# Graph attention aggregation, per-node feed-forward block and gated class head

A Trainium2 kernel in raw Bass, and a series of changes to it. Each change is traced through the code, then its result is given.

The kernel first walks 196 chunks of 128 edges and stores each aggregated chunk in the scratch tensor `agg_d`, using the ring `agg_ring` and, for the last `NL` chunks, the ring `agg_last`. It then corrects rows at chunk boundaries through `o_first`, `o_last` and `fix_rows`. A second phase walks 392 node tiles in pairs: SP loads `x_ring`, the pool engine gathers aggregated rows into `g_ring`, the scalar engine forms row statistics, PE does the matmuls, and the vector engine forms `y_ring` and the output. Every stage runs a fixed number of tiles behind the load (`L_BASE` to `L_OUT`), and `turns` gives this phase `b` equal to 0, 1 and 2, the last being the drain. Only counted semaphores order the engines, with each ring slot reused after a wait on its reader's or its store's count.

## The inputs

The reference program's inputs, by name, type and shape:

~~~text
x: float32 [50000, 768]
src: int32 [25000]
dst: int32 [25000]
L0_gnn_W: float32 [64, 64]
L0_gnn_attn_l: float32 [1, 12, 64]
L0_gnn_attn_r: float32 [1, 12, 64]
L0_gnn_W_res: float32 [64, 64]
L0_ffn_moe0_W1: float32 [768, 96]
L0_ffn_moe0_b1: float32 [96]
L0_ffn_moe0_W2: float32 [96, 768]
L0_ffn_moe0_b2: float32 [768]
L0_ffn_A1_W: float32 [5, 768, 96]
L0_ffn_A1_b: float32 [5, 96]
L0_ffn_A2_W: float32 [5, 96, 768]
L0_ffn_A2_b: float32 [5, 768]
L0_ffn_G_W: float32 [6, 768, 2]
L0_ffn_mids: int32 [64]
~~~

## The kernel

This version passes the check below. Parts that the changes do not touch are left out, as marked.

~~~python
import numpy as np
import concourse.bass as bass
from concourse import mybir
from contextlib import ExitStack
N_NODES = 50000
N_EDGES = 25000
D = 768
HEADS = 12
DH = D // HEADS
HID = 96
NCLS = 6
NEXP = 5
P = 128
NC = D // P
HC = P // DH
PAIR = 2
U = 196
XR = 14
GR = 7
NT = -(-N_NODES // (P * U)) * U
NQ = NT // PAIR
NP = NT * P
G = 7
BODY = 2 * G
EC = -(-N_EDGES // (P * BODY)) * BODY
NG = EC // G
NB = EC // BODY
EP = EC * P
HG = G * HEADS
EH = EC // 2
FTW = P + HC
PAD_NODE = NP - 1
NO_ROW = 1 << 20
BIG = 1e30
EPS = 1e-5
N_MEMSETS = 10
SLOPE = 0.2
AR = 2
LR = 5
NL = 10
L_NORM = 8
L_TR = 9
L_FT = 10
L_DT = 20
L_MSG = 20
L_SUM = 21
L_AGG = 22
NBLK = 3
BLK = 4 * P
L_BASE = 3
L_RES = 4
L_Y = 5
L_SQ = 6
L_N2 = 9
L_T2 = 10
L_UP = 12
L_DOWN = 14
L_OUT = 15
L_XT = 3
L_ST = 20
GT0 = [[0, 1, 0, 0, 1, 0], [0, 1, 0, 0, 0, 1], [0, 0, 1, 0, 1, 0],
       [0, 0, 1, 0, 0, 1], [0, 0, 0, 1, 1, 0], [0, 0, 0, 1, 0, 1]]
PAIRS = [[(j - 1, k - 1) for j in range(1, 6) for k in range(1, 6) if j != k and g[j] and g[k]] for g in GT0]
def turns(eng, n, drain):
    yield 0
    yield 1
    if n > 2:
        with eng.Fori(2, n) as b:
            yield b
    for b in range(drain):
        yield n + b
def settle(eng):
    eng.nop(nofuse=True)
def exists(t, n):
    return not isinstance(t, int) or 0 <= t < n
def at_least(eng, sem, value):
    if not isinstance(value, int) or value > 0:
        eng.wait_ge(sem, value)
def gnn_ffn_kernel(nc, x, x_cols, edges, dst_next, dst_prev, dst_ends, chunk_base, sel_heads,
                   eye, w_gnn, w_gnn_bd, w_res_bd, attn, w1, b1, w2, b2, a1w, a1b, a2w, a2b, gw, out):
    f32 = mybir.dt.float32
    f32r = mybir.dt.float32r
    i32 = mybir.dt.int32
    ALU = mybir.AluOpType
    ACT = mybir.ActivationFunctionType
    AX = mybir.AxisListType
    ds = bass.ds
    with ExitStack() as ctx:
        def sb(name, shape, dt=f32):
            return ctx.enter_context(nc.sbuf_tensor(name, shape, dt))
        def sem(name):
            return ctx.enter_context(nc.semaphore(name))
        agg_d = nc.dram_tensor("agg_scratch", [EP, D], f32).ap()
        tab_d = nc.dram_tensor("tab_scratch", [HG, NG, 4], f32).ap()
        row_d = nc.dram_tensor("row_scratch", [NP, 1], i32).ap()
        cls_d = nc.dram_tensor("cls_scratch", [NCLS, D], f32).ap()
        arena = sb("arena", [P, 37288])
        def part(lo, *shape, rows=P):
            size = 1
            for s in shape:
                size *= s
            flat = arena[0:rows, lo:lo + size]
            if len(shape) == 2:
                return flat.rearrange("p (a b) -> p a b", b=shape[1])
            if len(shape) == 3:
                return flat.rearrange("p (a b c) -> p a b c", b=shape[1], c=shape[2])
            return flat
# ... lines 108 to 112 left out
        agg_ring = part(35752, AR, D)
        agg_last = part(6912, LR, D)
        x_ring = part(0, XR, D)
        xt_ring = part(10752, GR, D)
# ... lines 117 to 197 left out
        mv1 = sb("mv1", [P, XR // PAIR, 3])
        s_st = sb("s_st", [P, XR // PAIR, PAIR])
        q_st = sb("q_st", [P, XR // PAIR, 4])
        ve_n = sb("ve_n", [P, XR // PAIR, 4])
# ... lines 202 to 210 left out
        ps = ctx.enter_context(nc.psum_tensor("ps", [P, 8, 512], f32))
        def sums(b, co):
            return sum2_ps if isinstance(b, int) and co > EC - L_SUM + L_FT and (EC - 1 - co) % 2 == 1 else sum_ps
        def twice(b, co):
            return 1 if isinstance(b, int) and co > EC - L_SUM + L_FT + 1 else 0
        def agg_row(b, co, v):
            if isinstance(b, int) and co >= EC - NL:
                return agg_last[:, (co - EC + NL) % LR, :]
            return agg_ring[:, v % AR, :]
        def landed(b, co, v):
            if isinstance(b, int) and co >= EC - NL:
                return d_agl[(co - EC + NL) % LR]
            return d_agg[v % AR]
        def pair(n):
            return ps[:, 2 * n:2 * n + 2, :].rearrange("p a b -> p (a b)")[:, 0:D]
# ... lines 226 to 285 left out
        s_eo = sem("s_eo")
        d_agl = [sem(f"d_agl{u}") for u in range(LR)]
        d_agg = [sem(f"d_agg{u}") for u in range(AR)]
        d_tab = sem("d_tab")
        l_tab = sem("l_tab")
# ... lines 291 to 313 left out
        s_ven = sem("s_ven")
        s_rn = sem("s_rn")
        s_base = sem("s_base")
        s_res = sem("s_res")
        s_z1 = sem("s_z1")
        s_y = sem("s_y")
        s_sq2 = sem("s_sq2")
        s_n2 = sem("s_n2")
        s_tp2 = sem("s_tp2")
# ... lines 323 to 343 left out
        x_v = x.rearrange("(q p k) c -> q p k c", p=P, k=PAIR)
        out_v = out.rearrange("(q p k) c -> q p k c", p=P, k=PAIR)
        row_v = row_d.rearrange("(q p k) c -> q p (k c)", p=P, k=PAIR)
        agg_v = agg_d.rearrange("(c p) d -> c p d", p=P)
        tail_v = agg_d.rearrange("(i c e) d -> c i e d", i=2, e=P)
        NCONST = 10
        VW = 2 * HEADS + 2
        OFF = 2 * HEADS
        block = ctx.enter_context(nc.Block())
        @block.sync
        def _(sp):
            sp.dma_start(ident[:], eye).then_inc(l_const, 16)
            sp.dma_start(w_dup[:, 0:DH], w_gnn).then_inc(l_const, 16)
            sp.dma_start(w_dup[:, DH:P], w_gnn).then_inc(l_const, 16)
            sp.dma_start(attn_sb[:], attn).then_inc(l_const, 16)
            sp.dma_start(wgv[:, :, 0:P], w_gnn_bd[:, None, :].to_broadcast([P, NC, P])).then_inc(l_const, 16)
            sp.dma_start(wr_bd[:], w_res_bd).then_inc(l_const, 16)
            sp.dma_start(w1_sb, w1.rearrange("(c p) h -> p c h", p=P)).then_inc(l_const, 16)
            sp.dma_start(b1_sb[:], b1.rearrange("(p a) -> p a", a=1)).then_inc(l_const, 16)
            sp.dma_start(w2_sb[0:HID, :], w2).then_inc(l_const, 16)
            sp.dma_start(w2_sb[HID:HID + 1, :], b2.rearrange("(a c) -> a c", a=1)).then_inc(l_const, 16)
            sp.dma_start(gw_sb[:], gw.rearrange("(c p) g -> p c g", p=P)).then_inc(l_cls, 16)
            sp.dma_start(a1b_sb[:], a1b).then_inc(l_cls, 16)
            sp.dma_start(cb_sb[:], chunk_base).then_inc(l_fix, 16)
            sp.wait_ge(s_rowinit, 1)
            sp.dma_start(row_d.rearrange("(p n) o -> p (n o)", p=P), row_init).then_inc(d_rowinit, 16)
            for b in turns(sp, NB, 2):
                for i in range(BODY):
                    co_ = BODY * b + i - L_AGG
                    if exists(co_, EC):
                        v = (i - L_AGG) % AR
                        sp.wait_ge(s_eo, co_ + 1)
                        sp.dma_start(agg_v[ds(co_, 1)].rearrange("a p d -> p (a d)"), agg_row(b, co_, v))\
                            .then_inc(landed(b, co_, v), 16)
                    if isinstance(b, int) and co_ == EC - 12:
                        sp.wait_ge(s_ecol, EC)
                        sp.wait_ge(s_tr, NBLK * EC)
                        sp.wait_ge(s_ag, 2 * EC)
                        sp.dma_start(row_i, dst_ends.rearrange("(o n) e -> o n e", o=1).to_broadcast([P, 2, EC]))\
                            .then_inc(l_fix, 16)
                        sp.dma_start(sel_sb, sel_heads).then_inc(l_fix, 16)
            sp.wait_ge(d_scat_first, 16 * G)
            sp.wait_ge(d_scat[0], 16 * (EC // 2 - G))
            sp.wait_ge(d_scat[1], 16 * (EC // 2))
            for b in turns(sp, NT // U, 1):
                for u in range(U):
                    t = b * U + u
                    if u % PAIR == 0 and exists(t, NT):
                        v = u % XR
                        j = v // PAIR
                        n = U // XR * b + u // XR
                        q = b * (U // PAIR) + u // PAIR
                        if isinstance(t, int) and t == (XR - LR) // PAIR * PAIR:
                            for w in range(LR):
                                sp.wait_ge(d_agl[w], 16 * (NL // LR))
                        at_least(sp, s_y, t - XR + PAIR)
                        settle(sp)
                        sp.dma_start(x_ring[:, v:v + PAIR, :], x_v[ds(q, 1)].rearrange("q p k c -> p (q k) c"))\
                            .then_inc(d_x[j], 16)
                        at_least(sp, d_g[(u - XR) % GR], 16 * (U // GR * b + (u - XR) // GR + 1))
                        settle(sp)
                        at_least(sp, d_g[(u - XR + 1) % GR], 16 * (U // GR * b + (u - XR + 1) // GR + 1))
                        settle(sp)
                        sp.dma_start(nrow[:, v:v + PAIR], row_v[ds(q, 1)].rearrange("q p k -> p (q k)"))\
                            .then_inc(d_x[j], 16)
                    tx = t - L_XT
                    if exists(tx, NT):
# ... lines 411 to 415 left out
                    if isinstance(t, int) and t == NT + 10:
                        sp.wait_ge(s_y, NT)
                        sp.dma_start(a1_sb, a1w.rearrange("(c p) a h -> p c a h", p=P)).then_inc(l_cls, 16)
                        sp.dma_start(a2_sb[0:HID, :, :], a2w).then_inc(l_cls, 16)
# ... lines 420 to 431 left out
            sp.wait_ge(d_clsx, 16)
            sp.wait_ge(s_y, NT)
            sp.dma_start(co[:, 0, :], cls_d).then_inc(l_clsx, 16)
            for u in range(XR // PAIR):
# ... lines 436 to 440 left out
        def _(pool):
# ... lines 442 to 487 left out
            for u in range(AR):
                pool.wait_ge(d_agg[u], 16 * ((EC - NL) // AR))
            for u in range(LR):
                pool.wait_ge(d_agl[u], 16 * (NL // LR))
            pool.wait_ge(s_idx, 1)
            for n in range(2):
                pool.indirect_dma_start(o_first[:, n, :], None, agg_d,
                                        bass.IndirectOffsetOnAxis(idx_i[:, n:n + 1], 0)).then_inc(d_first, 16)
            pool.wait_ge(d_first, 32)
            pool.wait_ge(s_cte, 1)
            pool.tensor_tensor(o_first.rearrange("p n (h d) -> p n h d", h=HEADS),
                               o_first.rearrange("p n (h d) -> p n h d", h=HEADS),
                               coef_t[:, :, 2, :][:, :, :, None].to_broadcast([EH, 2, HEADS, DH]), ALU.mult)\
                .then_inc(s_ofirst, 1)
            for n in range(2):
                pool.wait_ge(s_frow, n + 1)
                pool.indirect_dma_start(agg_d, bass.IndirectOffsetOnAxis(idx_i[:, n:n + 1], 0),
                                        fix_rows[:, n, :], None).then_inc(d_fix, 16)
            for b in turns(pool, NT // U, 1):
                for u in range(U):
                    t = b * U + u
                    tb_ = t - L_BASE
                    if exists(tb_, NT):
                        v = (u - L_BASE) % XR
                        w = (v // PAIR + 1) % (XR // PAIR)
                        g = (u - L_BASE) % GR
                        pool.wait_ge(s_rn, b * (U // PAIR) + (u - L_BASE) // PAIR + 1)
                        at_least(pool, s_z1, tb_ - GR + 1)
                        settle(pool)
                        pool.tensor_scalar(g_ring[:, g, :].rearrange("p (c f) -> p c f", f=P),
                                           csr_neg[:, None, :].to_broadcast([P, NC, P]),
                                           mv1[:, w, 2 * (v % PAIR):2 * (v % PAIR) + 1], r_n[:, w, v % PAIR:v % PAIR + 1],
                                           ALU.mult, ALU.mult).then_inc(s_base, 1)
                    ty = t - L_N2
                    if exists(ty, NT):
                        v = (u - L_N2) % XR
                        w = (v // PAIR + 4) % (XR // PAIR)
                        k = v % PAIR
                        pool.wait_ge(s_rn, b * (U // PAIR) + (u - L_N2) // PAIR + 4)
                        at_least(pool, s_tp2, ty - 1)
                        settle(pool)
                        pool.tensor_scalar(n2[:, v % 2, :], y_ring[:, v, :], nm_n[:, w, k:k + 1],
                                           r_n[:, w, PAIR + k:PAIR + k + 1], ALU.add, ALU.mult).then_inc(s_n2, 1)
                    if exists(tb_, NT):
                        v = (u - L_BASE) % XR
                        g = (u - L_BASE) % GR
                        pool.wait_ge(d_x[v // PAIR], 32 * (U // XR * b + (u - L_BASE) // XR + 1))
                        pool.wait_ge(s_base, tb_ + 1)
                        if isinstance(b, int) and tb_ == 0:
                            pool.wait_ge(d_fix, 32)
                        settle(pool)
                        pool.indirect_dma_start(g_ring[:, g, :], None, agg_d,
                                                bass.IndirectOffsetOnAxis(nrow[:, v:v + 1], 0),
                                                bounds_check=EP - 1, oob_is_err=False).then_inc(d_g[g], 16)
                    q = b * (U // PAIR) + u // PAIR
                    if u % PAIR == 0 and exists(q - 1, NQ + 3):
                        w = u // PAIR % (XR // PAIR)
                        pool.wait_ge(s_ven, q)
                        settle(pool)
                        pool.tensor_tensor(r_n[:, w, :], ve_n[:, w, :], half[:, 0:4], ALU.pow).then_inc(s_rn, 1)
        @block.scalar
        def _(act):
            act.dma_start(e_all[:], edges).then_inc(l_edges, 16)
            act.dma_start(dstp, dst_prev).then_inc(l_edges, 16)
            act.dma_start(dstn, dst_next).then_inc(l_edges, 16)
            for b in turns(act, NB, 2):
                for i in range(BODY):
                    c = BODY * b + i
                    cn = c - L_NORM
                    if exists(cn, EC):
                        v = (i - L_NORM) % BODY
                        w, k = v // G, v % G
                        act.wait_ge(s_nm, 2 * b + (i - L_NORM) // G + 1)
                        nc.scalar.activation(xs_ring[:, v, :], xs_ring[:, v, :], ACT.Identity,
                                             bias=nm_a[:, w, k:k + 1], scale=r_a[:, w, 2 * k:2 * k + 1])\
                            .then_inc(s_norm, 1)
                    gx = 2 * b + (i - 18) // G
                    if (i - 18) % G == 0 and exists(gx, NG):
                        act.wait_ge(s_z, gx + 1)
                        nc.scalar.activation(w_row[:], f_row[:], ACT.Exp).then_inc(s_exp, 1)
                    ct = c - L_TR
                    if exists(ct, EC):
                        v = (i - L_TR) % 2
                        at_least(act, s_ft, ct - 1)
                        at_least(act, s_sc, ct - 1)
                        for k in range(NBLK):
                            act.wait_ge(s_tr, NBLK * ct + k + 1)
                            nc.scalar.activation(both_t[:, v, k * BLK:(k + 1) * BLK], ps[:, k, :], ACT.Copy).then_inc(s_etr, 1)
                    cf = c - L_FT
# ... lines 577 to 591 left out
            nc.scalar.activation(gap, gap, ACT.Exp).then_inc(s_gexp, 1)
            for u in range(AR):
                act.wait_ge(d_agg[u], 16 * ((EC - NL) // AR))
            for u in range(LR):
                act.wait_ge(d_agl[u], 16 * (NL // LR))
            act.dma_start(o_last, tail_v[:, :, P - 1, :]).then_inc(d_last, 16)
            act.wait_ge(s_keep, 1)
            nc.scalar.activation(keep_b.rearrange("p (a b) e -> p a b e", b=2),
                                 ps[:, 3:6, 0:2 * EC].rearrange("p a (b e) -> p a b e", e=EC), ACT.Copy).then_inc(s_keb, 1)
            for b in turns(act, NT // U, 1):
                for u in range(U):
                    t = b * U + u
                    ts = t - 1
                    if exists(ts, NT):
                        v, k = (u - 1) % XR, (u - 1) % PAIR
                        w = (v // PAIR + 1) % (XR // PAIR)
                        act.wait_ge(s_st1, 2 * t - 1)
                        nc.scalar.activation(junk[:, 0, :], x_ring[:, v, :], ACT.Square, bias=mv1[:, w, 2 * k:2 * k + 1],
                                             scale=-1.0, accum_out=q_st[:, w, k:k + 1]).then_inc(s_st1, 1)
                    tb_ = t - L_T2
                    if exists(tb_, NT):
                        v, k = (u - L_T2) // PAIR % 2, (u - L_T2) % PAIR
                        act.wait_ge(s_tp2, tb_ + 1)
                        at_least(act, s_up, b * (U // PAIR) + (u - L_T2) // PAIR - 1)
                        if isinstance(b, int) and tb_ < PAIR:
                            nc.scalar.activation(cls_t[:, :, tb_:NCLS:PAIR],
                                                 pair(0).rearrange("p (c n) -> p c n", c=NC)[:, :, 0:NCLS // PAIR],
                                                 ACT.Copy).then_inc(s_clst, 1)
                        nc.scalar.activation(t2_hi[:, v, :, k * P:(k + 1) * P],
                                             pair(0).rearrange("p (c n) -> p c n", c=NC), ACT.Copy).then_inc(s_te2, 1)
                    tq = t - L_SQ
                    if exists(tq, NT):
                        v = (u - L_SQ) % XR
                        w = (v // PAIR + 4) % (XR // PAIR)
                        k = v % PAIR
                        act.wait_ge(s_y, tq + 1)
                        at_least(act, s_sq2, tq)
                        nc.scalar.activation(junk[:, 1, :], y_ring[:, v, :], ACT.Square, bias=s_st[:, w, k:k + 1],
                                             scale=-float(D), accum_out=q_st[:, w, 2 + k:3 + k]).then_inc(s_sq2, 1)
                    th = b * (U // PAIR) + (u - L_UP - 1) // PAIR
                    if (u - L_UP) % PAIR == 1 and exists(th, NQ):
                        v = (u - L_UP - 1) // PAIR % 2
                        act.wait_ge(s_up, th + 1)
                        nc.scalar.activation(ps[0:HID, 6 + v, 0:PAIR * P], ps[0:HID, 6 + v, 0:PAIR * P], ACT.Gelu, bias=b1_sb[:])\
                            .then_inc(s_h, 1)
                        act.wait_ge(s_h, th + 1)
                        at_least(act, s_down, PAIR * th - PAIR)
                        nc.scalar.activation(h_hi[0:HID, v, :], ps[0:HID, 6 + v, 0:PAIR * P], ACT.Copy).then_inc(s_hhi, 1)
                    if exists(t, NT):
                        v, k = u % XR, u % PAIR
                        w = (v // PAIR + 1) % (XR // PAIR)
                        act.wait_ge(d_x[v // PAIR], 32 * (U // XR * b + u // XR + 1))
                        at_least(act, s_st1, 2 * t)
                        at_least(act, s_base, t - XR + 1)
                        nc.scalar.activation(junk[:, 0, :], x_ring[:, v, :], ACT.Copy, scale=1.0 / D,
                                             accum_out=mv1[:, w, 2 * k:2 * k + 1])\
                            .then_inc(s_st1, 1)
            act.wait_ge(l_cls, 16 * 5)
            act.wait_ge(s_ch, 1)
            for a in range(NEXP):
                nc.scalar.activation(hc[0:HID, a, :], ps[0:HID, 0, a * NCLS:(a + 1) * NCLS], ACT.Gelu,
                                     bias=a1b_sb[:, a:a + 1]).then_inc(s_chg, 1)
            act.wait_ge(s_cmax, 1)
            nc.scalar.activation(gt[:, 4:6], gt[:, 0:2], ACT.Exp).then_inc(s_cexp, 1)
        @block.tensor
        def _(pe):
            pe.wait_ge(l_const, 16 * NCONST)
# ... lines 659 to 668 left out
            def transposes(dst, src, done):
                for c in range(NC):
                    last = nc.tensor.transpose(dst[:, c * P:(c + 1) * P], src[:, c * P:(c + 1) * P], ident[:])
                last.then_inc(done, 1)
            for b in turns(pe, NB, 2):
                for i in range(BODY):
# ... lines 675 to 727 left out
                    if exists(cf, EC):
# ... lines 729 to 733 left out
                        last.then_inc(s_sc, 1)
                    co_ = c - L_SUM
                    if exists(co_, EC):
                        v = (i - L_SUM) % BODY
                        pe.wait_ge(s_msg, co_ + 1)
                        pe.wait_ge(s_mask, co_ + 1)
                        at_least(pe, s_eo, co_ - twice(b, co_))
                        if isinstance(b, int) and co_ == EC - L_SUM + L_FT + 1:
                            pe.wait_ge(s_eft, EC)
                        to = sums(b, co_)
                        nc.tensor.matmul(to[:, 0:4 * P].rearrange("p (a f) -> p a f", f=P), mask_ring[:, v % 2, :],
                                         ft_ring[:, v, 0:4, 0:P], start=True, stop=True)
# ... lines 746 to 778 left out
            for b in turns(pe, NT // U, 1):
                for u in range(U):
                    t = b * U + u
                    tt = t - L_T2
                    if exists(tt, NT):
                        pe.wait_ge(s_n2, tt + 1)
                        at_least(pe, s_lo2, tt)
                        transposes(pair(0), n2[:, (u - L_T2) % 2, :], s_tp2)
                    tu = t - L_UP
                    if exists(tu, NT):
                        q = b * (U // PAIR) + (u - L_UP) // PAIR
                        v, k = (u - L_UP) // PAIR % 2, (u - L_UP) % PAIR
                        if k == 0:
                            pe.wait_ge(s_lo2, tu + PAIR)
# ... lines 793 to 797 left out
                        if k == PAIR - 1:
                            last.then_inc(s_up, 1)
                    td = t - L_DOWN
                    if exists(td, NT):
                        v = (u - L_DOWN) // PAIR % 2
                        f = slice((u - L_DOWN) % PAIR * P, ((u - L_DOWN) % PAIR + 1) * P)
                        pe.wait_ge(s_hlo, b * (U // PAIR) + (u - L_DOWN) // PAIR + 1)
                        at_least(pe, s_o, td)
                        for lo, hi in ((0, 512), (512, D)):
# ... lines 807 to 809 left out
                        last.then_inc(s_down, 1)
                    tr = t - L_RES
                    if exists(tr, NT):
                        g = (u - L_RES) % GR
                        pe.wait_ge(d_xt[g], 16 * (U // GR * b + (u - L_RES) // GR + 1))
                        at_least(pe, s_y, tr)
                        for i in range(NC):
                            last = nc.tensor.matmul(pair(1)[:, i * P:(i + 1) * P], xt_ring[:, g, i * P:(i + 1) * P],
# ... lines 818 to 840 left out
        def _(dve):
            done = [0]
            def link_up(ins):
                done[0] += 1
                ins.then_inc(s_dve, 1)
                dve.wait_ge(s_dve, done[0])
            V = nc.vector
# ... lines 848 to 854 left out
            V.memset(hm[:], 0.0).then_inc(s_memset, 1)
            V.memset(s_st[:], 0.0).then_inc(s_memset, 1)
            V.memset(q_st[:], 0.0).then_inc(s_memset, 1)
            V.memset(mv1[:], 0.0).then_inc(s_memset, 1)
# ... lines 859 to 897 left out
            def per_head(a):
                return a.rearrange("p (n h) -> p n h", h=HC)
            for b in turns(dve, NB, 2):
                for i in range(BODY):
# ... lines 902 to 940 left out
                    if exists(ca, EC):
# ... lines 942 to 945 left out
                        if not isinstance(b, int) or ca < EC - NL:
                            at_least(dve, d_agg[v % AR], 16 * (BODY // AR * b + (i - L_AGG) // AR))
                        elif ca >= EC - NL + LR:
                            dve.wait_ge(d_agl[(ca - EC + NL) % LR], 16)
                        V.scalar_tensor_tensor(agg_row(b, ca, v).rearrange("p (c f) -> p c f", f=P),
                                               csr[:, None, :].to_broadcast([P, NC, P]), nmd_b[:, w, j:j + 1],
# ... lines 952 to 1090 left out
                            o_last.rearrange("p n (h d) -> p n h d", h=HEADS),
                            coef_t[:, :, 0, :][:, :, :, None].to_broadcast([EH, 2, HEADS, DH]), ALU.mult)\
                .then_inc(s_olast, 1)
            for j in range(NC):
                dve.wait_ge(s_ftr, 2 * (j // 2) + 2)
                dve.wait_ge(s_keb, 1)
                V.tensor_tensor_scan(chain_o[:, j, 1:EC + 1], keep_b[:, j, :],
                                     ps[:, j // 2, j % 2 * EC:(j % 2 + 1) * EC], 0.0,
                                     ALU.mult, ALU.add).then_inc(s_fixt, 1)
            for n in range(2):
                back = (pair(3) if n == 0 else pair(0))[0:EH, :]
                dve.wait_ge(s_ftb, n + 1)
                link_up(V.tensor_tensor(fix_rows[:, n, :].rearrange("p (h d) -> p h d", h=HEADS),
                                        back.rearrange("p (h d) -> p h d", h=HEADS),
                                        coef_t[:, n, 1, :][:, :, None].to_broadcast([EH, HEADS, DH]), ALU.mult))
                dve.wait_ge(s_ofirst, 1)
                V.tensor_tensor(fix_rows[:, n, :], fix_rows[:, n, :], o_first[:, n, :], ALU.add).then_inc(s_frow, 1)
            for b in turns(dve, NT // U, 1):
                for u in range(U):
                    t = b * U + u
                    to = t - L_OUT
                    if exists(to, NT):
                        v = (u - L_OUT) % XR
                        dve.wait_ge(s_down, to + 1)
                        if isinstance(b, int) and to < PAIR:
                            V.tensor_copy(cls_x[:, to, :], y_ring[0:NCLS // PAIR, v, :]).then_inc(s_clsx, 1)
                            dve.wait_ge(s_clsx, to + 1)
                        V.tensor_tensor(y_ring[:, v, :], y_ring[:, v, :], pair(2), ALU.add).then_inc(s_o, 1)
                    ty = t - L_Y
                    if exists(ty, NT):
                        v = (u - L_Y) % XR
                        g = (u - L_Y) % GR
                        w = (v // PAIR + 1) % (XR // PAIR)
                        w4 = (v // PAIR + 4) % (XR // PAIR)
                        k = v % PAIR
                        dve.wait_ge(s_res, ty + 1)
                        dve.wait_ge(s_rn, b * (U // PAIR) + (u - L_Y) // PAIR + 1)
                        dve.wait_ge(d_g[g], 16 * (U // GR * b + (u - L_Y) // GR + 1))
                        V.scalar_tensor_tensor(pair(1), pair(1), r_n[:, w, k:k + 1], g_ring[:, g, :],
                                               ALU.mult, ALU.add).then_inc(s_z1, 1)
                        dve.wait_ge(s_z1, ty + 1)
                        if v % PAIR == 0:
                            at_least(dve, d_out[v // PAIR], 16 * (U // XR * b + (u - L_Y) // XR))
                        V.scalar_tensor_tensor(y_ring[:, v, :], pair(1), 0.0, x_ring[:, v, :], ALU.max, ALU.add,
                                               accum_out=s_st[:, w4, k:k + 1]).then_inc(s_y, 1)
                    tl = t - L_T2
                    if exists(tl, NT):
                        v, k = (u - L_T2) // PAIR % 2, (u - L_T2) % PAIR
                        f = slice(k * P, (k + 1) * P)
                        dve.wait_ge(s_te2, tl + 1)
                        V.tensor_tensor(t2_lo[:, v, :, f], pair(0).rearrange("p (c n) -> p c n", c=NC),
                                        t2_hi[:, v, :, f].bitcast(f32), ALU.subtract).then_inc(s_lo2, 1)
                    q = b * (U // PAIR) + u // PAIR
                    if u % PAIR == 0 and exists(q - 1, NQ + 3):
                        w = u // PAIR % (XR // PAIR)
                        if isinstance(q, int):
                            at_least(dve, s_st1, 4 * min(q, NQ))
                            at_least(dve, s_sq2, PAIR * (q - 3))
                        else:
                            dve.wait_ge(s_st1, 4 * q)
                            dve.wait_ge(s_sq2, PAIR * (q - 3))
                        V.tensor_scalar(ve_n[:, w, 0:2], q_st[:, w, 0:2], 1.0 / D, EPS, ALU.mult, ALU.add)
                        V.tensor_scalar(nm_n[:, w, :], s_st[:, w, :], -1.0 / D, None, ALU.mult)
                        V.tensor_scalar(ve_n[:, w, 2:4], q_st[:, w, 2:4], 1.0 / D ** 3, EPS, ALU.mult, ALU.add)\
                            .then_inc(s_ven, 1)
                    th = b * (U // PAIR) + (u - L_UP - 1) // PAIR
                    if (u - L_UP) % PAIR == 1 and exists(th, NQ):
                        v = (u - L_UP - 1) // PAIR % 2
                        dve.wait_ge(s_hhi, th + 1)
                        at_least(dve, s_down, PAIR * th - PAIR)
                        V.tensor_tensor(h_lo[0:HID, v, :], ps[0:HID, 6 + v, 0:PAIR * P], h_hi[0:HID, v, :].bitcast(f32),
                                        ALU.subtract).then_inc(s_hlo, 1)
            dve.wait_ge(s_chg, NEXP)
            for s in range(2):
                for i in range(NCLS):
                    a, c = PAIRS[i][s]
                    last = V.tensor_copy(hm[:, s, c, i:i + 1], hc[:, a, i:i + 1])
            last.then_inc(s_chm, 1)
            dve.wait_ge(s_cg, 1)
            link_up(V.tensor_tensor(lg[:], ps[0:NCLS, 1, 0:2 * NCLS].rearrange("p (i g) -> p i g", g=2),
                                    ident[0:NCLS, 0:NCLS][:, :, None].to_broadcast([NCLS, NCLS, 2]), ALU.mult))
            link_up(V.tensor_reduce(gt[:, 0:2], lg[:].rearrange("p i g -> p g i"), axis=AX.X, op=ALU.add))
            link_up(V.tensor_tensor(gt[:, 2:3], gt[:, 0:1], gt[:, 1:2], ALU.max))
            V.tensor_scalar(gt[:, 0:2], gt[:, 0:2], gt[:, 2:3], None, ALU.subtract).then_inc(s_cmax, 1)
            dve.wait_ge(s_cexp, 1)
            link_up(V.tensor_tensor(gt[:, 6:7], gt[:, 4:5], gt[:, 5:6], ALU.add))
            link_up(V.reciprocal(gt[:, 7:8], gt[:, 6:7]))
            link_up(V.tensor_scalar(gt[:, 4:6], gt[:, 4:6], gt[:, 7:8], None, ALU.mult))
            link_up(V.tensor_tensor(gt[:, 8:9], gt[:, 4:5], gt[:, 5:6], ALU.min))
            link_up(V.tensor_scalar(gt[:, 10:12], gt[:, 4:6], gt[:, 8:9], None, ALU.is_gt))
            link_up(V.tensor_tensor(gt[:, 10:12], gt[:, 10:12], gt[:, 4:6], ALU.mult))
            link_up(V.tensor_tensor(gt[:, 12:13], gt[:, 10:11], gt[:, 11:12], ALU.add))
            link_up(V.tensor_scalar(gt[:, 12:13], gt[:, 12:13], 1e-6, None, ALU.max))
            link_up(V.reciprocal(gt[:, 13:14], gt[:, 12:13]))
# ... lines 1185 to 1191 left out
def kernel(x, src, dst, L0_gnn_W, L0_gnn_attn_l, L0_gnn_attn_r, L0_gnn_W_res, L0_ffn_moe0_W1, L0_ffn_moe0_b1,
# ... lines 1193 to 1196 left out
    def rows(a, n, fill):
        a = np.asarray(a)
        return np.concatenate([a, np.full((n - a.shape[0],) + a.shape[1:], fill, a.dtype)])
    def block_diagonal(w):
        out = np.zeros((P, P), w.dtype)
        for i in range(HC):
            out[i * DH:(i + 1) * DH, i * DH:(i + 1) * DH] = w.T
        return out
# ... lines 1205 to 1237 left out
    for name, a in arrays.items():
        a = np.ascontiguousarray(a)
        sent[f"in_{name}"] = a
        args.append(nc.dram_tensor(f"in_{name}", a.shape, mybir.dt.from_np(a.dtype), kind="ExternalInput").ap())
    args.append(nc.dram_tensor("out", (NP, D), mybir.dt.float32, kind="ExternalOutput").ap())
# ... lines 1243 to 1246 left out
~~~

## The check

Each version is built for the chip and then run in the instruction-level simulator with its race detector on. The run must end, and the outputs must be finite and agree with the reference within bounds. A version can fail by a data race (a PSUM bank conflict among them), a semaphore race, a deadlock, NaN or inf, wrong values, a read of memory that it has not written, or a refusal by the build. The simulator fills memory that was never written with NaN and refuses most reads of bytes that still belong to an earlier tile.

## Change 1, to the kernel above

~~~diff
--- before.py
+++ after.py
@@ -1141,7 +1141,7 @@
                         V.tensor_tensor(t2_lo[:, v, :, f], pair(0).rearrange("p (c n) -> p c n", c=NC),
                                         t2_hi[:, v, :, f].bitcast(f32), ALU.subtract).then_inc(s_lo2, 1)
                     q = b * (U // PAIR) + u // PAIR
-                    if u % PAIR == 0 and exists(q - 1, NQ + 3):
+                    if u % PAIR == 0 and exists(q - 1, NQ + 4):
                         w = u // PAIR % (XR // PAIR)
                         if isinstance(q, int):
                             at_least(dve, s_st1, 4 * min(q, NQ))
~~~

This extends the guard on the vector engine's statistics step by one, so that the step also runs at `q` equal to `NQ + 4`. Two things are to be checked: whether the `ve_n` and `nm_n` slots written at the added `q` are no longer needed by the pool engine, and whether `s_sq2` reaches `PAIR * (q - 3)` at every `q`.

At `q` 200 (`b` 2, `u` 8, step 400) the slot is `w` = 4, last filled at `q` 193. The pool engine read that `ve_n` slot before raising `s_rn` to 193, and the vector engine's wait for tile 391 asked `s_rn` for 196. `nm_n` slot 4 served pair 189, and `dve.wait_ge(s_te2, tl + 1)` with `tl` 390 follows `n2` of tile 390. Both slots are free.

`s_sq2` gains one per tile in the scalar engine's `tq` stage, 392 in all. With the old guard the largest demand is `PAIR * (q - 3)` = 392 at `q` 199. The added step asks for 394, which no instruction can supply.

The vector engine stops there, before its three `tensor_scalar` writes. In step 400 it had done `to` 385, so `s_o` stands at 386. PE at `td` 387 waits for 387 and parks, having raised `s_up` to 195. The scalar engine's `th` 195 asks `s_up` for 196 and parks too. SP's remaining output work needs the same missing tiles, so nothing can move.

Verdict: it deadlocks.

Result: the version deadlocked.

~~~text
DeadlockException: Deadlock detected!
simulate(): machine quiescent with 23 timeline(s) still parked — deadlock:
  core 0 I-16794: parked on SemWait { wait: SyncWait { sync_type: semaphore, id: 234, ant_name: Some("s_up"), wait_mode: sem_ge_imm, wait_value: Some(196), wait_reg: None }, receive_overhead_ns: 8 }
  core 0 I-16796: parked on DeviceAcquire { device: Engine { engine: Activation, component: WAIT_STAGE }, role: OTHER, parts: DeviceParts { mask: 65535, mode: 0 } }
  core 0 I-32106: parked on DeviceAcquire { device: Engine { engine: PE, component: WAIT_STAGE }, role: OTHER, parts: DeviceParts { mask: 65535, mode: 0 } }
  core 0 I-32106: parked on SemWait { wait: SyncWait { sync_type: semaphore, id: 239, ant_name: Some("s_o"), wait_mode: sem_ge_imm, wait_value: Some(387), wait_reg: None }, receive_overhead_ns: 29 }
[cut]
~~~

## Change 2, to the kernel above

~~~diff
--- before.py
+++ after.py
@@ -48,14 +48,14 @@
 NBLK = 3
 BLK = 4 * P
 L_BASE = 3
-L_RES = 4
-L_Y = 5
-L_SQ = 6
-L_N2 = 9
-L_T2 = 10
-L_UP = 12
-L_DOWN = 14
-L_OUT = 15
+L_RES = 6
+L_Y = 7
+L_SQ = 8
+L_N2 = 11
+L_T2 = 12
+L_UP = 14
+L_DOWN = 16
+L_OUT = 17
 L_XT = 3
 L_ST = 20
 GT0 = [[0, 1, 0, 0, 1, 0], [0, 1, 0, 0, 0, 1], [0, 0, 1, 0, 1, 0],
@@ -521,9 +521,9 @@
                     ty = t - L_N2
                     if exists(ty, NT):
                         v = (u - L_N2) % XR
-                        w = (v // PAIR + 4) % (XR // PAIR)
+                        w = (v // PAIR + 5) % (XR // PAIR)
                         k = v % PAIR
-                        pool.wait_ge(s_rn, b * (U // PAIR) + (u - L_N2) // PAIR + 4)
+                        pool.wait_ge(s_rn, b * (U // PAIR) + (u - L_N2) // PAIR + 5)
                         at_least(pool, s_tp2, ty - 1)
                         settle(pool)
                         pool.tensor_scalar(n2[:, v % 2, :], y_ring[:, v, :], nm_n[:, w, k:k + 1],
@@ -540,7 +540,7 @@
                                                 bass.IndirectOffsetOnAxis(nrow[:, v:v + 1], 0),
                                                 bounds_check=EP - 1, oob_is_err=False).then_inc(d_g[g], 16)
                     q = b * (U // PAIR) + u // PAIR
-                    if u % PAIR == 0 and exists(q - 1, NQ + 3):
+                    if u % PAIR == 0 and exists(q - 1, NQ + 4):
                         w = u // PAIR % (XR // PAIR)
                         pool.wait_ge(s_ven, q)
                         settle(pool)
@@ -622,7 +622,7 @@
                     tq = t - L_SQ
                     if exists(tq, NT):
                         v = (u - L_SQ) % XR
-                        w = (v // PAIR + 4) % (XR // PAIR)
+                        w = (v // PAIR + 5) % (XR // PAIR)
                         k = v % PAIR
                         act.wait_ge(s_y, tq + 1)
                         at_least(act, s_sq2, tq)
@@ -1121,7 +1121,7 @@
                         v = (u - L_Y) % XR
                         g = (u - L_Y) % GR
                         w = (v // PAIR + 1) % (XR // PAIR)
-                        w4 = (v // PAIR + 4) % (XR // PAIR)
+                        w5 = (v // PAIR + 5) % (XR // PAIR)
                         k = v % PAIR
                         dve.wait_ge(s_res, ty + 1)
                         dve.wait_ge(s_rn, b * (U // PAIR) + (u - L_Y) // PAIR + 1)
@@ -1132,7 +1132,7 @@
                         if v % PAIR == 0:
                             at_least(dve, d_out[v // PAIR], 16 * (U // XR * b + (u - L_Y) // XR))
                         V.scalar_tensor_tensor(y_ring[:, v, :], pair(1), 0.0, x_ring[:, v, :], ALU.max, ALU.add,
-                                               accum_out=s_st[:, w4, k:k + 1]).then_inc(s_y, 1)
+                                               accum_out=s_st[:, w5, k:k + 1]).then_inc(s_y, 1)
                     tl = t - L_T2
                     if exists(tl, NT):
                         v, k = (u - L_T2) // PAIR % 2, (u - L_T2) % PAIR
@@ -1141,14 +1141,14 @@
                         V.tensor_tensor(t2_lo[:, v, :, f], pair(0).rearrange("p (c n) -> p c n", c=NC),
                                         t2_hi[:, v, :, f].bitcast(f32), ALU.subtract).then_inc(s_lo2, 1)
                     q = b * (U // PAIR) + u // PAIR
-                    if u % PAIR == 0 and exists(q - 1, NQ + 3):
+                    if u % PAIR == 0 and exists(q - 1, NQ + 4):
                         w = u // PAIR % (XR // PAIR)
                         if isinstance(q, int):
                             at_least(dve, s_st1, 4 * min(q, NQ))
-                            at_least(dve, s_sq2, PAIR * (q - 3))
+                            at_least(dve, s_sq2, PAIR * (q - 4))
                         else:
                             dve.wait_ge(s_st1, 4 * q)
-                            dve.wait_ge(s_sq2, PAIR * (q - 3))
+                            dve.wait_ge(s_sq2, PAIR * (q - 4))
                         V.tensor_scalar(ve_n[:, w, 0:2], q_st[:, w, 0:2], 1.0 / D, EPS, ALU.mult, ALU.add)
                         V.tensor_scalar(nm_n[:, w, :], s_st[:, w, :], -1.0 / D, None, ALU.mult)
                         V.tensor_scalar(ve_n[:, w, 2:4], q_st[:, w, 2:4], 1.0 / D ** 3, EPS, ALU.mult, ALU.add)\
~~~

This delays the node-phase stages from `L_RES` to `L_OUT` by two tiles and moves the second statistics one pair later in slot index, waits and guards. Two things are to be checked: whether the `s_st`, `q_st`, `nm_n` and `r_n` slots agree with the `s_sq2` and `s_rn` counts through the last pair, and whether `x_ring`, `g_ring`, `xt_ring` and `y_ring` slots outlive their later readers.

For pair p the `y_ring` write puts its sums in `s_st` slot (p + 5) % 7. The scalar engine's square takes its bias from that slot and fills `q_st` columns 2 and 3 there. The vector step at `q` = p + 5 reads slot `q` % 7 after asking `s_sq2` for `PAIR * (q - 4)` = 2(p + 1), both squares of pair p. Those squares sit in scalar steps 2p + 8 and 2p + 9, the vector wait in step 2p + 10. `n2` waits for `s_rn` at p + 5 and reads `nm_n` and `r_n` slot p + 5. Pair 195 gives `q` 200, within both guards, and needs 392 squares, exactly `NT`.

`x_ring` reloads tiles t and t + 1 after `s_y` reaches t - 12, which covers the previous occupants t - 14 and t - 13. `g_ring` is rewritten after `s_z1` covers tile `tb_` - 7. `y_ring` waits on `d_out` for the store of 14 tiles earlier. PE reads `xt_ring` with index and `d_xt` count both shifted by `L_RES`; the load, left out above, is untouched, and its refill falls at SP step i + 10, behind PE step i + 6, so a wait there on PE's count can still be met. These counts name tiles, so the delay keeps them true.

Verdict: it passes the check.

Result: the version passed the check.

## Change 3, on top of change 2

~~~diff
--- before.py
+++ after.py
@@ -36,7 +36,7 @@
 N_MEMSETS = 10
 SLOPE = 0.2
 AR = 2
-LR = 5
+LR = 6
 NL = 10
 L_NORM = 8
 L_TR = 9
~~~

This raises `LR` from 5 to 6, giving `agg_last` and `d_agl` one more slot while `NL` stays at 10. Two things are to be checked: whether `agg_last` shares no arena columns with `xt_ring` or other data still in use, and whether waits for `16 * (NL // LR)` on each `d_agl` cover every store counted there.

`part(6912, LR, D)` now spans six rows of 768 columns, 6912 to 11519. `x_ring` ends at column 10752, where `xt_ring` begins, so slot 5 of `agg_last` is slot 0 of `xt_ring`. SP waits on `d_agl` at `t` equal to (14 - 6) // 2 * 2 = 8, while `tx` 0 comes at `t` 3. No printed `d_agl` wait protects that overlap.

The last ten chunks, 186 to 195, use `d_agl` index (chunk - 186) % 6. Chunks 186 to 191 raise semaphores 0 to 5, and chunks 192 to 195 raise 0 to 3 a second time. The pool, scalar and SP engines ask for `16 * (NL // LR)` = 16, so four stores are covered by none of these waits.

The pool engine's store waits are met once the chunks up to 191 have landed. Its `indirect_dma_start` into `o_first` then fetches 98 rows for each of two columns, a row per chunk, from `agg_d`. Rows of chunks 192 to 195 can still be unwritten scratch, which the simulator holds as NaN. The overlap comes later, since SP's node loop follows its wait for `s_eo` at 196, so NaN enters through the gather first.

Verdict: it produces NaN or inf.

Result: the version produced NaN or inf.

~~~text
NonfiniteError: agg_scratch has 3072 nan elements, 4.081632653061225% of the runs that the gather moves
~~~

## Change 4, to the kernel above

~~~diff
--- before.py
+++ after.py
@@ -1141,14 +1141,14 @@
                         V.tensor_tensor(t2_lo[:, v, :, f], pair(0).rearrange("p (c n) -> p c n", c=NC),
                                         t2_hi[:, v, :, f].bitcast(f32), ALU.subtract).then_inc(s_lo2, 1)
                     q = b * (U // PAIR) + u // PAIR
-                    if u % PAIR == 0 and exists(q - 1, NQ + 3):
+                    if u % PAIR == 0 and exists(q - 1, NQ + 4):
                         w = u // PAIR % (XR // PAIR)
                         if isinstance(q, int):
                             at_least(dve, s_st1, 4 * min(q, NQ))
-                            at_least(dve, s_sq2, PAIR * (q - 3))
+                            at_least(dve, s_sq2, PAIR * (q - 4))
                         else:
                             dve.wait_ge(s_st1, 4 * q)
-                            dve.wait_ge(s_sq2, PAIR * (q - 3))
+                            dve.wait_ge(s_sq2, PAIR * (q - 4))
                         V.tensor_scalar(ve_n[:, w, 0:2], q_st[:, w, 0:2], 1.0 / D, EPS, ALU.mult, ALU.add)
                         V.tensor_scalar(nm_n[:, w, :], s_st[:, w, :], -1.0 / D, None, ALU.mult)
                         V.tensor_scalar(ve_n[:, w, 2:4], q_st[:, w, 2:4], 1.0 / D ** 3, EPS, ALU.mult, ALU.add)\
~~~

This lowers the vector engine's `s_sq2` wait by one pair and extends its statistics step to `q` equal to `NQ + 4`, leaving slots and other engines alone. Two things are to be checked: whether the `ve_n` slot written at the added `q` has already been read by the pool engine, and whether `PAIR * (q - 4)` covers the `q_st` writes read at `q`.

`q` 200 writes `ve_n` and `nm_n` slot 200 % 7 = 4, last filled at `q` 193. The vector engine's wait for tile 391 had `s_rn` at 196, so the pool engine's `ALU.pow` of 193 is over. `nm_n` slot 4 served pair 189, and `s_te2` at 391 follows `n2` of tile 390. The pool engine waits for `s_ven` no further than 199. The added wait asks `s_sq2` for 2 * 196 = 392, which is its total.

At `q` the second statistics belong to pair q - 4, tiles 2q - 8 and 2q - 7, squared in scalar steps 2q - 2 and 2q - 1. `PAIR * (q - 4)` counts only tiles below 2q - 8. Up to `q` 196, however, `s_st1` at 4q needs the first square of scalar step 2q. The Trainium skill (PSUM — Partial Sum Buffer) calls ScalarE's queue strict FIFO, so both squares precede it.

For `q` 197 to 199 the vector engine has just waited for `s_te2` at 2q - 9. That copy belongs to scalar step 2q, again behind both squares. At 200 the slot's older finite values are read and go unused.

Verdict: it passes the check.

Result: the version passed the check.
